# A change to a kernel

A Trainium2 kernel in raw Bass. Each change is traced through the code before it is run; then its result is given, and at the end why.

## The inputs

From the reference program:

~~~python
kernel_name = 'mk_vit_tower_cls_d1_tok_img1024_r4_7c8c5a'
~~~

The reference program's inputs, by name, type and shape:

~~~text
x: float32 [8, 64, 256, 4]
cls_tok: float32 [1, 1, 256]
L0_tok_Wq_w: float32 [64, 64]
L0_tok_Wq_b: float32 [64]
L0_tok_Wk_w: float32 [64, 64]
L0_tok_Wk_b: float32 [64]
L0_tok_Wv_w: float32 [64, 64]
L0_tok_Wv_b: float32 [64]
L0_tok_w_bias: float32 [256, 256]
L0_tok_out_w: float32 [256, 256]
L0_tok_out_b: float32 [256]
L0_tok_ln_g: float32 [256]
L0_tok_ln_b: float32 [256]
L0_tok_local_mask: bool [256, 256]
L0_attn_Wq: float32 [256, 256]
L0_attn_Wk: float32 [256, 256]
L0_attn_Wv: float32 [256, 256]
L0_attn_Wb: float32 [16, 256]
L0_attn_Wo: float32 [256, 256]
L0_attn_conv_q: float32 [256, 4]
L0_attn_conv_k: float32 [256, 4]
L0_attn_conv_v: float32 [256, 4]
L0_attn_o_norm_w: float32 [16]
L0_ffn_Wg: float32 [8, 256]
L0_ffn_W1: float32 [8, 512, 256]
L0_ffn_W2: float32 [8, 512, 256]
L0_ffn_W3: float32 [8, 256, 512]
~~~

## The kernel

This version passes the check below. Parts that the changes do not touch are left out, as marked.

~~~python
from contextlib import ExitStack
import concourse.bass as bass
from concourse import mybir
F32 = mybir.dt.float32
I32 = mybir.dt.int32
U32 = mybir.dt.uint32
BF16 = mybir.dt.bfloat16
U8 = mybir.dt.uint8
ALU = mybir.AluOpType
ACT = mybir.ActivationFunctionType
AX = mybir.AxisListType.X
ds = bass.ds
P = 128
B, F, L, H, D = 8, 64, 256, 4, 64
C = H * F
T = L + 1
NH, HD = 16, C // 16
TAPS = 4
RING = 16
PART = RING // 2
E, FF, TOPK = 8, 512, 2
CJ = C // P
FJ = FF // P
TT = L // P
NTILE = B * TT + 1
# ... lines 26 to 28 left out
ROW = C + 2
REGION = B * T + P
EPS_LN = 1e-5
# ... lines 32 to 34 left out
class Steps:
    def __init__(self, eng, sem):
        self.eng, self.sem, self.base, self.n = eng, sem, 0, 0
    def mark(self, ins):
        ins.then_inc(self.sem, 1)
        self.n += 1
        return self.base + self.n
    def link(self, ins):
        self.eng.wait_ge(self.sem, self.mark(ins))
# ... lines 44 to 56 left out
def vit_block(nc, x_ch, x_tok, cls_tok, tWq, tWk, tWv, tbq, tbk, tbv, w_bias, mask, out_w, out_b, ln_g, ln_b,
              aWq, aWk, aWv, aWb, aWo, conv_q, conv_k, conv_v, o_norm, Wg, W1, W2, W3, out):
    with ExitStack() as ctx:
        def sb(name, shape, dt=F32):
            return ctx.enter_context(nc.sbuf_tensor(name, shape, dt))
        def sem(name):
            return ctx.enter_context(nc.semaphore(name))
        expert_in = nc.dram_tensor("expert_in", [E * REGION, ROW], F32).ap()
        pair_out = nc.dram_tensor("pair_out", [TOPK * (NTILE * P + 1), C], F32).ap()
        ident = sb("ident", [P, P])
        ones = sb("ones", [P, P])
        before = sb("before", [P, P])
        bdq = sb("bdq", [P, P])
        bdkv = sb("bdkv", [P, 2, P])
        neg_bq = sb("neg_bq", [P, 1])
        kv_bias = sb("kv_bias", [P, 2, 2, D])
        ew = sb("ew", [P, 2, L])
        wmask8 = sb("wmask8", [P, 2, L], U8)
        wmask = sb("wmask", [P, 2, L])
# ... lines 76 to 78 left out
        lnb = sb("lnb", [P, C])
# ... lines 80 to 89 left out
        x1T = big[:, 0:CJ * B * T].rearrange("p (j b t) -> p j b t", j=CJ, b=B)
        squares = big[:, 0:HD * T].rearrange("p (d t) -> p d t", d=HD)
        nbk = squares
        x2 = big[:, :].rearrange("p (n c) -> p n c", c=ROW)
# ... lines 94 to 121 left out
        xtok = lent(0, [2, TT, C])
        kvb = lent(1024, [2, CJ, L])
        ekv = lent(2048, [2, 2, 2, C])
# ... lines 125 to 127 left out
        hs = lent(6144, [TT, C])
        x1 = lent(6656, [2, TT, C])
        x1c = lent(7680, [C])
        pre = cut(0, [3, T + TAPS - 1])
# ... lines 132 to 135 left out
        squares_q = cut(0, [HD, T])
        vL = cut(WORK - HD * T, [HD, T])
        qS = cut(0, [RING, HD, HD])
        prod = cut(4096, [2, HD, HD + 1])
        outer = cut(4640, [HD, HD])
        S = cut(4896, [HD, HD])
        u = cut(5152, [HD])
        pairs = wqkv[:, 0:2, :, :].rearrange("p w j (m d) -> p (w j m d)", d=HD)[:, 0:PART * HD * 8].rearrange(
            "p (t m d) -> p t m d", t=PART, m=HD)
        fours = wqkv[:, 2, :, :].rearrange("p j c -> p (j c)").rearrange("p (t m d) -> p t m d", t=PART, m=HD)
        eights = outw[:, 0, :].rearrange("p (t m d) -> p t m d", t=PART, m=HD)
# ... lines 147 to 151 left out
        xsT = cut(4612, [2, C])
# ... lines 153 to 155 left out
        ys = cut(7684, [2, C])
        got = cut(0, [NTILE, TOPK, C])
        stats = sb("stats", [P, 2, 2, 6])
        mv = sb("mv", [P, 2, TT, 2])
# ... lines 160 to 165 stand in the diff
        top = sb("top", [P, NTILE, 8])
        topi = sb("topi", [P, NTILE, 8], U32)
        topf = sb("topf", [P, NTILE, TOPK])
        iota_e = sb("iota_e", [P, E])
        iota_t = sb("iota_t", [P, NT])
        hot = sb("hot", [P, TOPK, NTILE, E])
# ... lines 172 to 175 left out
        token2 = sb("token2", [P, NTILE])
# ... lines 177 to 183 left out
        slot = sb("slot", [P, TOPK, NTILE], U32)
        zslot = sb("zslot", [P, E], I32)
        gate = sb("gate", [P, TOPK, NTILE])
        gexp = sb("gexp", [P, NTILE])
# ... lines 188 to 198 left out
        kvp = [ps[:, n, :].rearrange("p (j c) -> p j c", j=CJ) for n in range(2)]
        qp = ps[:, 2, :].rearrange("p (j l) -> p j l", j=CJ)
        ndp = [ps[:, 3 + n, :].rearrange("p (w l) -> p w l", w=2) for n in range(2)]
# ... lines 202 to 207 stand in the diff
        ld_down = sem("ld_down")
        zslot_ready = sem("zslot_ready")
        zeroed = sem("zeroed")
        near_step = sem("near_step")
        near_ready = sem("near_ready")
# ... lines 213 to 218 left out
        ew_ready = sem("ew_ready")
        wm_ready = sem("wm_ready")
# ... lines 221 to 233 left out
        x1T_ready = sem("x1T_ready")
        c_ready = sem("c_ready")
        qkv_ready = sem("qkv_ready")
        taken = sem("taken")
        pad_ready = sem("pad_ready")
# ... lines 239 to 247 left out
        var_ready = sem("var_ready")
        rstd_ready = sem("rstd_ready")
# ... lines 250 to 252 left out
        scan_step = sem("scan_step")
# ... lines 254 to 282 left out
        ht_ready = sem("ht_ready")
        hidT_ready = sem("hidT_ready")
        y2_ready = sem("y2_ready")
# ... lines 286 to 312 stand in the diff
        for n, (w, c) in enumerate(((aWk, conv_k), (aWq, conv_q), (aWv, conv_v))):
            attn_loads += [(wqkv[:, n, :, :], w.rearrange("(a p) t -> p a t", p=P)),
# ... lines 315 to 321 stand in the diff
                          (w2[:, e, :, :], W2[e].rearrange("(a p) f -> p a f", p=P))]
        N_FFN = 16 * len(ffn_loads)
        def ge(eng, s, v):
            if not (isinstance(v, int) and v <= 0):
                eng.wait_ge(s, v)
        def apart(eng, s, v):
            if not isinstance(v, int):
                v = eng.to_reg(v)
                eng.wait_ge(ld_small, N_SMALL)
# ... lines 331 to 333 left out
        def _(sp):
            def load_x(b):
                sp.dma_start(xT[:, b.slot, :, :], x_ch[ds(b.n, 1), :, :].rearrange("o (a p) l -> p (o a) l", p=P)
                             ).then_inc(x_loaded[b.slot], 16)
# ... lines 338 to 348 stand in the diff
            def reload_x(b):
                ge(sp, q_ready, b.n - 1)
                ge(sp, h_taken, b.n - 1)
                load_x(b)
            reload_x(fixed(2))
            for b in range(B):
                if b + 3 < B:
                    reload_x(fixed(b + 3))
                for n in range(6):
                    if n == 3:
                        sp.wait_ge(taken, 7 * b + 7)
                        sp.dma_start(betaL[b * NH:(b + 1) * NH, :], bet[0:NH, b % 2, :]).then_inc(brelay[b % 2], 16)
                    w, m = n // 2, n % 2
                    at = b * NH + m * (P // HD)
                    dst = vL[at:at + P // HD, :, :] if w == 2 else kq[at:at + P // HD, w, :, :]
                    sp.wait_ge(act_ready, 6 * b + n + 1)
                    sp.dma_start(dst, act_[:, n % 3, :]).then_inc(relay[n % 3], 16)
            for dst, src in ffn_loads:
                sp.dma_start(dst, src).then_inc(ld_ffn, 16)
            for b in range(B):
                if b == 0:
                    sp.wait_ge(o_ready, 1)
                if b >= 2:
                    sp.wait_ge(p_ready, b - 1)
                    sp.wait_ge(oc_ready, b - 1)
                for m in range(CJ):
                    at = b * NH + m * (P // HD)
                    sp.dma_start(oT[:, b % 2, m, :], kq[at:at + P // HD, 1, :, :]).then_inc(oT_loaded[b % 2], 16)
            for s in range(2):
                sp.wait_ge(oT_loaded[s], 32 * (B // 2))
            for e in range(E):
                sp.dma_start(w3[:, e, :, :], W3[e].rearrange("(a p) c -> p a c", p=P)).then_inc(ld_down, 16)
            sp.wait_ge(pool_const, 10)
            sp.wait_ge(zslot_ready, 1)
            for e in range(E):
                row = sp.value_load(zslot[0:1, e:e + 1], min_val=0, max_val=E * REGION - P)
                sp.dma_start(expert_in[ds(row, P), :], zero_rows).then_inc(zeroed, 16)
            sp.wait_ge(etab_ready, 1)
            sp.wait_ge(zeroed, 16 * E)
            sp.wait_ge(scattered, 16 * TOPK * NTILE)
            def load_tile(j):
                row = sp.value_load(row_i[0:1, ds(j.n, 1)], min_val=0, max_val=E * REGION - P)
                sp.dma_start(xs[:, j.slot, :], expert_in[ds(row, P), :]).then_inc(xs_loaded[j.slot], 16)
            load_tile(fixed(0))
            load_tile(fixed(1))
            with sp.Fori(0, (NT - 2) // 2) as i:
                for j in pair(i)[:2]:
                    sp.wait_ge(xst_ready, j.n - 1)
                    sp.wait_ge(pair_ready, j.n - 1)
                    load_tile(j)
            for s in range(2):
                sp.wait_ge(ys_stored[s], 16 * (NT // 2))
            flat = pair_out[:, :].rearrange("(t k) c -> t (k c)", k=TOPK)
            for b in range(B):
                at = 1 + TT * P * b
                sp.dma_start(got[:, TT * b:TT * (b + 1), :, :].rearrange("p n k c -> p n (k c)"),
                             flat[at:at + TT * P, :].rearrange("(n p) c -> p n c", p=P)).then_inc(got_loaded[b], 16)
# ... lines 406 to 412 stand in the diff
                else:
                    sp.dma_start(out[:, 0, :], h[0:B, NTILE - 1, :]).then_inc(stored, 16)
            sp.wait_ge(stored, 16 * (B + 1))
        @block.gpsimd
        def _(pool):
# ... lines 418 to 420 left out
            nc.gpsimd.memset(eps_ln[:, :], EPS_LN).then_inc(pool_const, 1)
            nc.gpsimd.memset(ones[:, :], 1.0).then_inc(pool_const, 1)
            st.link(nc.gpsimd.memset(ident[:, :], 0.0))
            nc.gpsimd.affine_select(out=ident[:, :], in_=ident[:, :], compare_op=ALU.not_equal, fill=1.0,
# ... lines 425 to 434 left out
            st.link(nc.gpsimd.iota(token2[:, :], pattern=[[TOPK * P, NTILE]], base=TOPK, channel_multiplier=TOPK,
# ... lines 436 to 439 left out
            def newton(y, v, t, ready):
                st.link(nc.gpsimd.tensor_tensor(t, y, y, ALU.mult))
                step = st.mark(nc.gpsimd.tensor_tensor(t, v, t, ALU.mult))
                apart(pool, pool_step, step)
                st.link(nc.gpsimd.tensor_scalar(t, t, -0.5, 1.5, ALU.mult, ALU.add))
                nc.gpsimd.tensor_tensor(y, y, t, ALU.mult).then_inc(ready, 1)
            def rsqrt(number, n=TT, rows=P):
                v, y, t = newv[0:rows, 0:n], rstd[0:rows, 0, 0:n], newt[0:rows, 0:n]
                apart(pool, var_ready, number + 1)
                step = st.mark(nc.gpsimd.tensor_scalar(v, mv[0:rows, 0, 0:n, 1], EPS_LN, None, ALU.add))
                apart(pool, pool_step, step)
                st.link(nc.gpsimd.tensor_scalar(y.bitcast(I32), v.bitcast(I32), -0.5, float(SEED), ALU.mult, ALU.add))
                for k in range(3):
                    st.link(nc.gpsimd.tensor_tensor(t, y, y, ALU.mult))
                    step = st.mark(nc.gpsimd.tensor_tensor(t, v, t, ALU.mult))
                    apart(pool, pool_step, step)
                    st.link(nc.gpsimd.tensor_scalar(t, t, -0.5, 1.5, ALU.mult, ALU.add))
                    last = nc.gpsimd.tensor_tensor(y, y, t, ALU.mult)
                    if k < 2:
                        st.link(last)
                last.then_inc(rstd_ready, 1)
            def mix(b):
                pool.wait_ge(x_loaded[b.slot], 32 * b.half + 32)
                nc.gpsimd.tensor_tensor(xtok[:, b.slot, :, :], xtok[:, b.slot, :, :],
                                        outb[:, :].unsqueeze(1).to_broadcast([P, TT, C]),
                                        ALU.add).then_inc(xb_ready, 1)
                for lt in range(2):
                    pool.wait_ge(ek_ready, 2 * b.n + (lt + 1))
                    nc.gpsimd.tensor_tensor(
                        ekv[:, b.slot, lt, 0, :].rearrange("p (j c) -> p j c", j=CJ),
                        ekv[:, b.slot, lt, 1, :].rearrange("p (j c) -> p j c", j=CJ),
                        kvb[:, lt, :, P:2 * P], ALU.mult).then_inc(ekv_ready, 1)
            def turn(b, prev):
                if b is not None:
                    mix(b)
# ... lines 475 to 482 stand in the diff
                turn(fixed(n), fixed(n - 1))
            base, per = st.n, st.n - start_of
            with pool.Fori(0, (B - PEEL) // 2) as i:
# ... lines 486 to 492 left out
            newton(root[:, :], sumsq[:, :], roott[:, :], root_ready)
            G = nc.gpsimd.tensor_tensor
            def read_S(t, n):
                apart(pool, scan_step, 8 * t + 8)
                q_t = kq[:, 1, :, ds(t, 1)].rearrange("p d o -> p (o d)")
                G(qS[:, n % RING, :, :], S, q_t.unsqueeze(1).to_broadcast([P, HD, HD]), ALU.mult).then_inc(q_read, 1)
            def sum_piece(t, n):
# ... lines 500 to 507 left out
                if k < 4:
                    x, y = slice(at + 2 * k, at + 2 * k + 2), slice(2 * k, 2 * k + 2)
                    last = G(pairs[:, y], qS[:, x, :, 0:8], qS[:, x, :, 8:16], ALU.add)
                elif k < 6:
                    y = slice(4 * k - 16, 4 * k - 12)
                    last = G(fours[:, y], pairs[:, y, :, 0:4], pairs[:, y, :, 4:8], ALU.add)
                elif k == 6:
                    last = G(eights, fours[:, :, :, 0:2], fours[:, :, :, 2:4], ALU.add)
                else:
                    o = kq[:, 1, :, ds(t - (2 * PART - 1), PART)].rearrange("p m t -> p t m")
                    last = G(o, eights[:, :, :, 0], eights[:, :, :, 1], ALU.add)
# ... lines 519 to 526 left out
                    read_S(i * RING + (n + RING), n)
                    sum_piece(i * RING + (n + RING), n)
            read_S(T - 1, 0)
            pool.wait_ge(root_near, 2)
# ... lines 531 to 549 stand in the diff
                        rows = P if n < NTILE - 1 else B
                        for k in range(TOPK):
                            nc.gpsimd.indirect_dma_start(
                                out=expert_in, out_offset=bass.IndirectOffsetOnAxis(ap=slot[0:rows, k, n:n + 1], axis=0),
                                in_=x2[0:rows, n, :], in_offset=None).then_inc(scattered, 16)
# ... lines 555 to 559 left out
                    in_=ys[:, j.slot, :], in_offset=None).then_inc(ys_stored[j.slot], 16)
            results_out(fixed(0))
            results_out(fixed(1))
# ... lines 563 to 568 stand in the diff
                act.wait_ge(norm_step, n + 1)
# ... lines 570 to 582 stand in the diff
                    ge(act, nd_ready, 2 * b.n - 2)
                    nc.scalar.activation(ekv[:, b.slot, lt, 1, :].rearrange("p (j c) -> p j c", j=CJ),
                                         kvb[:, lt, :, 0:P], ACT.Exp).then_inc(ek_ready, 1)
                act.wait_ge(q_ready, b.n + 1)
                ge(act, y_ready, b.n)
                nc.scalar.activation(eq[:, :, :], qp, ACT.Exp, bias=neg_bq[:, 0:1], scale=-1.0).then_inc(eq_ready, 1)
            def mix_back(b):
                act.wait_ge(tr_ready, b.n + 1)
                nc.scalar.copy(x1T[:, :, ds(b.n, 1), 1:T].rearrange("p j o t -> p j (o t)"), trp
                               ).then_inc(x1T_ready, 1)
            def unit_in(b, n):
# ... lines 594 to 597 left out
                nc.scalar.copy(pre[:, n % 3, TAPS - 1:], bank)
                ge(act, act_ready, 6 * b.n + (n - 2))
                nc.scalar.mul(conv[:, n % 3, :], bank, taps[:, w, m, 3:4]).then_inc(taken, 1)
# ... lines 601 to 604 left out
            def beta_out(b):
                act.wait_ge(qkv_ready, 7 * b.n + 7)
                ge(act, brelay[b.slot], 16 * b.half)
                nc.scalar.copy(bet[0:NH, b.slot, :], ps[0:NH, 6 + b.slot, 0:T]).then_inc(taken, 1)
            def turn(b, prev, old):
                if old is not None:
                    for n in range(3):
                        unit_in(old, n)
                if b is not None:
                    mix_front(b)
                if old is not None:
# ... lines 616 to 620 left out
                    for n in range(3, 6):
                        unit_out(old, n)
                if prev is not None:
# ... lines 624 to 629 stand in the diff
            with act.Fori(0, (B - PEEL) // 2) as i:
                older, prev, one, two = around(i)
                turn(one, prev, older)
# ... lines 633 to 640 left out
            nc.scalar.activation(betaL[:, :], betaL[:, :], ACT.Exp, scale=-1.0).then_inc(beta_exp, 1)
# ... lines 642 to 646 left out
            def put_v(t, n):
                ge(act, scan_step, 8 * t - 12 if n >= 2 else 0)
                nc.scalar.activation(prod[:, n % 2, :, HD:HD + 1], vL[:, :, ds(t, 1)], ACT.Copy,
# ... lines 650 to 663 left out
            def near_rsqrt(b):
                rows, w = (P, TT) if b < B else (B, 1)
                act.wait_ge(var_ready, 2 * B + 2 + b)
                y = rstd[0:rows, b % 2, 0:w]
                nc.scalar.activation(y, mv[0:rows, b % 2, 0:w, 1], ACT.Ln, bias=eps_ln[0:rows, 0:1]
                                     ).then_inc(near_step, 1)
                act.wait_ge(near_step, b + 1)
                nc.scalar.activation(y, y, ACT.Exp, scale=-0.5).then_inc(near_ready, 1)
            near_rsqrt(0)
            for n in range(B + 1):
# ... lines 674 to 679 left out
                nc.scalar.copy(x2T[:, :, 0:w, 0:rows],
# ... lines 681 to 683 left out
            nc.scalar.activation(gexp[:, :], gexp[:, :], ACT.Exp).then_inc(ge_ready, 1)
            def transposed_in(j):
                act.wait_ge(xst_ready, j.n + 1)
                ge(act, gt_ready, j.n - 1)
                nc.scalar.copy(xsT[:, j.slot, :], ps[:, 4, 0:C]).then_inc(xsT_ready, 1)
# ... lines 689 to 692 left out
            def transposed_hidden(j):
                act.wait_ge(ht_ready, j.n + 1)
                ge(act, y2_ready, j.n - 1)
                nc.scalar.copy(hidT[:, j.slot, :], ps[:, 5, :]).then_inc(hidT_ready, 1)
            def result(j):
                act.wait_ge(y2_ready, j.n + 1)
                ge(act, ys_stored[j.slot], 16 * j.half)
                nc.scalar.copy(ys[:, j.slot, :], ps[:, 6, 0:C]).then_inc(ys_ready, 1)
            def turn(j, last, coming):
                silu(j)
                if last is not None:
                    transposed_hidden(last)
                if coming is not None:
                    transposed_in(coming)
                if last is not None:
# ... lines 708 to 714 left out
                for k in range(1, 5):
                    turn(tiles[k], tiles[k - 1], tiles[k + 1])
            for n in range(NT - 4, NT):
# ... lines 718 to 723 stand in the diff
            V = nc.vector
            def variance(src, n, rows=P, s=0):
                for t in range(n):
                    last = st.mark(V.bn_stats(stats[0:rows, 0, t, :], src(t)))
                apart(dve, dve_step, last)
                for t in range(n):
                    last = V.bn_aggr(mv[0:rows, s, t, :], stats[0:rows, 0, t, :])
                    if t < n - 1:
# ... lines 732 to 750 stand in the diff
                    ge(dve, ekv_ready, 2 * b.n + (lt - 1))
                    V.tensor_tensor(kvb[:, lt, :, :], kvp[lt],
                                    kv_bias[:, :, :, :].rearrange("p w r d -> p (w r d)").unsqueeze(1)
                                    .to_broadcast([P, CJ, 2 * P]), ALU.add).then_inc(kvb_ready, 1)
            def mixed(b):
                dve.wait_ge(eq_ready, b.n + 1)
                ge(dve, h_ready, b.n - 1)
                for j in range(CJ):
                    dve.wait_ge(nd_ready, 2 * b.n + (j + 1))
                    last = st.mark(V.scalar_tensor_tensor(out=den1[:, j, :], in0=eq[:, j, :], scalar=1.0,
                                                          in1=ndp[j][:, 1, :], op0=ALU.add, op1=ALU.mult))
                dve.wait_ge(dve_step, last)
                st.link(V.reciprocal(den1[:, :, :], den1[:, :, :]))
                for j in range(CJ):
                    last = V.tensor_tensor(yT[:, b.slot, j, :], ndp[j][:, 0, :], den1[:, j, :], ALU.mult)
                    if j == 0:
                        st.mark(last)
                last.then_inc(y_ready, 1)
            def first_variance(b):
                dve.wait_ge(h_ready, b.n + 1)
                dve.wait_ge(xb_ready, b.n + 1)
                V.tensor_tensor(hs[:, :, :], outp, xtok[:, b.slot, :, :], ALU.add).then_inc(h_taken, 1)
                dve.wait_ge(h_taken, b.n + 1)
                variance(lambda t: hs[:, t, :], TT)
            def h_tile(b, t):
                return h[:, ds(2 * b.n + t, 1), :].rearrange("p o c -> p (o c)")
            def first_norm(b):
                st.link(normed(2 * b.n + 1, lambda t: hs[:, t, :], lambda t: hs[:, t, :], TT))
                st.link(V.tensor_tensor(hs[:, :, :], hs[:, :, :], lng[:, :].unsqueeze(1).to_broadcast([P, TT, C]),
                                        ALU.mult))
                ht = h[:, ds(2 * b.n, TT), :]
                step = st.mark(V.tensor_tensor(ht, hs[:, :, :], lnb[:, :].unsqueeze(1).to_broadcast([P, TT, C]),
                                               ALU.add))
                apart(dve, dve_step, step)
                variance(lambda t: h_tile(b, t), TT)
            def second_norm(b):
                ge(dve, tr_ready, b.n - 1)
                normed(2 * b.n + 2, lambda t: x1[:, b.slot, t, :], lambda t: h_tile(b, t), TT).then_inc(x1_ready, 1)
            def convolve(b, half):
                units = range(3 * half, 3 * half + 3)
                steps = {}
                for k in (2, 1, 0):
                    for n in units:
                        if k == 2:
                            dve.wait_ge(taken, 7 * b.n + (n + 1))
                        else:
                            dve.wait_ge(dve_step, steps[n])
                        c = conv[:, n % 3, :]
                        last = V.scalar_tensor_tensor(out=c, in0=pre[:, n % 3, k:T + k],
                                                      scalar=taps[:, n // 2, n % 2, k:k + 1],
                                                      in1=c, op0=ALU.mult, op1=ALU.add)
                        if k:
                            steps[n] = st.mark(last)
                        else:
                            last.then_inc(conv_ready, 1)
            def turn(b, prev, old):
                if prev is not None:
                    mixed(prev)
                if b is not None:
                    keys_values(b)
                if prev is not None:
                    first_variance(prev)
                if old is not None:
                    convolve(old, 0)
                if prev is not None:
                    first_norm(prev)
                if old is not None:
                    convolve(old, 1)
# ... lines 819 to 824 stand in the diff
                start_of = st.n
                turn(fixed(n), fixed(n - 1), fixed(n - 2))
            base, per = st.n, st.n - start_of
# ... lines 828 to 836 left out
            st.link(V.tensor_scalar(betaL[:, :], betaL[:, :], 1.0, None, ALU.add))
            V.reciprocal(betaL[:, :], betaL[:, :]).then_inc(beta_ready, 1)
            dve.wait_ge(beta_ready, 1)
            st.link(V.tensor_scalar(nbeta[:, :], betaL[:, :], -1.0, None, ALU.mult))
            dve.wait_ge(sq_ready, 1)
            V.tensor_reduce(sumsq[:, :], squares.rearrange("p d t -> p t d"), AX, ALU.add).then_inc(sum_ready, 1)
# ... lines 843 to 845 left out
            st.link(V.tensor_reduce(eps_q[:, :], squares_q.rearrange("p d t -> p t d"), AX, ALU.add))
            st.link(V.tensor_scalar(eps_q[:, :], eps_q[:, :], EPS * EPS, EPS * HD, ALU.max, ALU.mult))
            dve.wait_ge(root_ready, 1)
            st.link(V.tensor_tensor(nbeta[:, :], nbeta[:, :], root[:, :], ALU.mult))
            step = st.mark(V.tensor_tensor(nbk, kq[:, 0, :, :], nbeta[:, :].unsqueeze(1).to_broadcast([P, HD, T]),
                                           ALU.mult))
            dve.wait_ge(dve_step, step)
            st.link(V.tensor_tensor(kq[:, 0, :, :], kq[:, 0, :, :], root[:, :].unsqueeze(1).to_broadcast([P, HD, T]),
# ... lines 854 to 868 stand in the diff
                    dve.wait_ge(scan_step, 8 * t + (i + 1))
# ... lines 870 to 877 stand in the diff
                    dve.wait_ge(scan_step, 8 * t + (i + 5))
                    V.tensor_tensor(S[:, m, :], S[:, m, :], outer[:, m, :], ALU.add).then_inc(scan_step, 1)
            step(0, 0, True)
# ... lines 881 to 883 left out
            for t, n in ((T - 1 - PART, PART), (T - 1, 1)):
                dve.wait_ge(q_read, t + n)
                last = V.tensor_reduce(kq[:, 1, :, t:t + n].rearrange("p m t -> p t m"),
                                       qS[:, t % RING:t % RING + n, :, :], AX, ALU.add).then_inc(o_done, 1)
            dve.wait_ge(o_sq, 2)
            st.link(V.tensor_reduce(sumsq[:, :], squares.rearrange("p d t -> p t d"), AX, ALU.add))
            V.scalar_tensor_tensor(out=sumsq[:, :], in0=sumsq[:, :], scalar=1.0 / HD, in1=eps_q[:, :],
                                   op0=ALU.mult, op1=ALU.add).then_inc(norm_step, 1)
            dve.wait_ge(root_ready, 2)
            V.tensor_tensor(kq[:, 1, :, :], kq[:, 1, :, :], root[:, :].unsqueeze(1).to_broadcast([P, HD, T]),
                            ALU.mult).then_inc(o_ready, 1)
            V.tensor_scalar(wo[:, :, :], wo[:, :, :], onw[:, 0:1], None, ALU.mult).then_inc(wo_ready, 1)
            def residual(b):
                rows, w = (P, TT) if b < B else (B, 1)
                dve.wait_ge(p_ready, b + 1)
                acc = ps[:, b % 2, :].rearrange("p (t c) -> p t c", t=TT)
# ... lines 900 to 908 stand in the diff
                tiles = slice(2 * b, 2 * b + w)
                dve.wait_ge(sc_ready, b + 1)
                V.tensor_copy(scores[0:rows, tiles, :],
                              ps[0:rows, 4 + b % 2, 0:w * E].rearrange("p (t e) -> p t e", t=w)).then_inc(sc_taken, 1)
                dve.wait_ge(sc_taken, b + 1)
                for n in range(2 * b, 2 * b + w):
                    last = st.mark(V.max(top[0:rows, n, :], scores[0:rows, n, :]))
                dve.wait_ge(dve_step, last)
                for n in range(2 * b, 2 * b + w):
                    last = st.mark(V.max_index(topi[0:rows, n, :], top[0:rows, n, :], scores[0:rows, n, :]))
                dve.wait_ge(dve_step, last)
                st.link(V.tensor_copy(topf[0:rows, tiles, :], topi[0:rows, tiles, 0:TOPK]))
                for k in range(TOPK):
                    last = st.mark(V.tensor_tensor(hot[0:rows, k, tiles, :],
                                                   topf[0:rows, tiles, k:k + 1].to_broadcast([rows, w, E]),
                                                   iota_e[0:rows, :].unsqueeze(1).to_broadcast([rows, w, E]),
                                                   ALU.is_equal))
                st.mark(V.tensor_copy(x2[0:rows, tiles, C + 1], topf[0:rows, tiles, 0]))
                if b == B:
                    last = st.mark(V.memset(hots[:, b % 2, 0:w, :], 0.0))
                dve.wait_ge(dve_step, last)
                V.tensor_tensor(hots[0:rows, b % 2, 0:w, :], hot[0:rows, 0, tiles, :], hot[0:rows, 1, tiles, :],
                                ALU.add).then_inc(hot_ready, 1)
            def slots(b):
                rows, w = (P, TT) if b < B else (B, 1)
                tiles = slice(2 * b, 2 * b + w)
                bank = ps[:, 6 + b % 2, 0:(TT + 1) * E].rearrange("p (t e) -> p t e", e=E)
                dve.wait_ge(rank_ready, b + 1)
                V.tensor_tensor(place[:, 0:w, :], bank[:, 0:w, :],
                                tot[:, b, :].unsqueeze(1).to_broadcast([P, w, E]), ALU.add).then_inc(place_ready, 1)
                V.tensor_tensor(tot[:, b + 1, :], tot[:, b, :], bank[:, TT, :], ALU.add).then_inc(place_ready, 1)
                dve.wait_ge(place_ready, 2 * b + 2)
                last = st.mark(V.tensor_tensor(pick[0:rows, :, 0:w, :], hot[0:rows, :, tiles, :],
                                               place[0:rows, 0:w, :].unsqueeze(1).to_broadcast([rows, TOPK, w, E]),
                                               ALU.mult))
                dve.wait_ge(dve_step, last)
                st.link(V.tensor_reduce(slotf[0:rows, :, 0:w], pick[0:rows, :, 0:w, :], AX, ALU.add))
                V.tensor_copy(slot[0:rows, :, tiles], slotf[0:rows, :, 0:w]).then_inc(slot_ready, 1)
            V.memset(top[:, NTILE - 1, :], 0.0)
# ... lines 948 to 967 left out
            for e in range(E):
                st.link(V.tensor_tensor(start[:, e + 1:e + 2], start[:, e:e + 1], ntile_f[:, e:e + 1], ALU.add))
            def by_tile(v):
                return v.unsqueeze(1).to_broadcast([P, NT, E])
            tiles = iota_t[:, :].unsqueeze(2).to_broadcast([P, NT, E])
            step = st.mark(V.tensor_tensor(cmp[:, :, :], tiles, by_tile(start[:, 0:E]), ALU.is_ge))
            st.mark(V.tensor_tensor(tile_row[:, :, :], tiles, by_tile(start[:, 0:E]), ALU.subtract))
            dve.wait_ge(dve_step, step)
            st.mark(V.tensor_reduce(etab_f[:, :], cmp[:, :, :], AX, ALU.add))
            st.mark(V.tensor_tensor(sel[:, :, 0:E - 1], cmp[:, :, 0:E - 1], cmp[:, :, 1:E], ALU.subtract))
            st.link(V.tensor_copy(sel[:, :, E - 1], cmp[:, :, E - 1]))
            st.link(V.scalar_tensor_tensor(out=tile_row[:, :, :], in0=tile_row[:, :, :], scalar=float(P),
                                           in1=by_tile(count[:, :]), op0=ALU.mult, op1=ALU.min))
            st.link(V.tensor_tensor(tile_row[:, :, :], tile_row[:, :, :], by_tile(region[:, :]), ALU.add))
            st.link(V.tensor_tensor(tile_row[:, :, :], tile_row[:, :, :], sel[:, :, :], ALU.mult))
            st.mark(V.tensor_reduce(row_f[:, :], tile_row[:, :, :], AX, ALU.add))
            st.link(V.tensor_scalar(etab_f[:, :], etab_f[:, :], -1.0, None, ALU.add))
            st.mark(V.tensor_copy(row_i[:, :], row_f[:, :]))
# ... lines 986 to 988 left out
            st.link(V.tensor_scalar(gate[:, 0, :], gexp[:, :], 1.0, None, ALU.add))
            st.link(V.reciprocal(gate[:, 0, :], gate[:, 0, :]))
            st.link(V.tensor_tensor(gate[:, 1, :], gexp[:, :], gate[:, 0, :], ALU.mult))
            def pairs_of(j):
                dve.wait_ge(xs_loaded[j.slot], 16 * j.half + 16)
                V.tensor_tensor(other[:, j.slot:j.slot + 1], xs[:, j.slot, C + 1:C + 2], etab_f[:, ds(j.n, 1)],
# ... lines 995 to 997 left out
                V.tensor_tensor(pair_id[:, j.slot:j.slot + 1], other[:, j.slot:j.slot + 1],
                                xs[:, j.slot, C:C + 1], ALU.add).then_inc(pair_ready, 1)
            def gated(j):
# ... lines 1001 to 1004 left out
                V.tensor_tensor(hid[:, j.slot, :], sil, ps[:, 2 + j.slot, :], ALU.mult).then_inc(hid_ready, 1)
# ... lines 1006 to 1008 left out
                for j in pair(i)[:2]:
                    gated(j)
            for b in range(B + 1):
# ... lines 1012 to 1037 stand in the diff
                    ge(pe, kvb_ready, 2 * b.n + (lt - 1))
                    for j in range(CJ):
                        last = mm(kvp[lt][:, j, :], xT[:, b.slot, j, lt * P:(lt + 1) * P],
                                  bdkv[:, :, :].rearrange("p w c -> p (w c)"), start=True, stop=True)
# ... lines 1042 to 1046 left out
            def sums(b):
                pe.wait_ge(ekv_ready, 2 * b.n + 2)
                ge(pe, y_ready, b.n)
                for j in range(CJ):
                    for w in range(2):
                        for s in range(2):
                            last = mm(ndp[j][:, w, :], ekv[:, b.slot, s, w, j * P:(j + 1) * P], ew[:, s, :],
                                      start=(s == 0), stop=(s == 1))
                    last.then_inc(nd_ready, 1)
            def project(b):
                pe.wait_ge(y_ready, b.n + 1)
                ge(pe, x1T_ready, b.n + 1)
# ... lines 1059 to 1063 left out
            def turn_x1(b):
                pe.wait_ge(x1_ready, b.n + 1)
                for t in range(TT):
                    for j in range(CJ):
                        last = nc.tensor.transpose(trp[:, j, t * P:(t + 1) * P], x1[:, b.slot, t, j * P:(j + 1) * P],
                                                   ident[:, :])
                last.then_inc(tr_ready, 1)
            def proj(b, units):
                rhs = [x1T[:, j, ds(b.n, 1), :].rearrange("p o t -> p (o t)") for j in range(CJ)]
# ... lines 1073 to 1082 left out
            def turn(b, prev, old, coming):
                if old is not None:
                    pe.wait_ge(x1T_ready, old.n + 2)
                    proj(old, range(0, 3))
                if prev is not None:
                    project(prev)
                if b is not None:
                    if isinstance(b.n, int) and b.n == 0:
                        pe.wait_ge(ew_ready, 1)
                    sums(b)
                if old is not None:
                    proj(old, range(3, 7))
                if coming is not None:
# ... lines 1096 to 1103 stand in the diff
                turn(fixed(n), fixed(n - 1), fixed(n - 2), fixed(n + 1) if n < PEEL - 1 else None)
            with pe.Fori(0, (B - PEEL) // 2) as i:
                older, prev, one, two = around(i)
# ... lines 1107 to 1111 left out
            def attn_out(b):
# ... lines 1113 to 1118 left out
                for t in range(w):
                    for m in range(CJ):
                        lhsT = oT[:, b % 2, m, 1 + t * P:1 + (t + 1) * P] if b < B else oTc[:, m, :]
                        last = mm(ps[0:rows, b % 2, t * C:(t + 1) * C], lhsT, wo[:, m, :],
                                  start=(m == 0), stop=(m == CJ - 1))
                last.then_inc(p_ready, 1)
            def score(b):
# ... lines 1126 to 1128 left out
                for t in range(w):
                    for j in range(CJ):
                        last = nc.tensor.transpose(
                            ps[:, 2 + b % 2, :].rearrange("p (j t r) -> p j t r", j=CJ, t=TT)[:, j, t, 0:rows],
                            x2[0:rows, 2 * b + t, j * P:(j + 1) * P], ident[0:rows, 0:rows])
# ... lines 1134 to 1163 left out
            pe.wait_ge(ld_ffn, N_FFN)
# ... lines 1165 to 1256 left out
~~~

## The check

Each version is built for the chip and then run in the instruction-level simulator with its race detector on. The run must end, and the outputs must be finite and agree with the reference within bounds. A version can fail by a data race, a semaphore race, a deadlock, NaN or inf, wrong values, a read of memory that it has not written, or a refusal by the build. The simulator fills memory that was never written with NaN and refuses most reads of bytes that still belong to an earlier tile.

## Change 1, to the kernel above

~~~diff
--- before.py
+++ after.py
@@ -160,6 +160,8 @@
         rstd = sb("rstd", [P, 2, TT])
         newv = sb("newv", [P, TT])
         newt = sb("newt", [P, TT])
+        var_eps = sb("var_eps", [P, 2, TT])
+        refined = sb("refined", [P, 2, TT])
         eps_ln = sb("eps_ln", [P, 1])
         cst = sb("cst", [P, 10])
         scores = sb("scores", [P, NTILE, E])
@@ -202,6 +204,7 @@
         outp = ps[:, 5, :].rearrange("p (t c) -> p t c", t=TT)
         trp = ps[:, 5, :].rearrange("p (j t) -> p j t", j=CJ)
         clp = ps[:, 7, 0:CJ * B].rearrange("p (j b) -> p j b", j=CJ)
+        ld_first = sem("ld_first")
         ld_small = sem("ld_small")
         ld_attn = sem("ld_attn")
         ld_ffn = sem("ld_ffn")
@@ -286,27 +289,29 @@
         ys_ready = sem("ys_ready")
         ys_stored = [sem(f"ys_stored{s}") for s in range(2)]
         got_loaded = [sem(f"got_loaded{n}") for n in range(B + 1)]
-        fin_ready = sem("fin_ready")
+        share_ready = sem("share_ready")
+        half_ready = sem("half_ready")
+        fin_ready = [sem(f"fin_ready{s}") for s in range(2)]
         stored = sem("stored")
         dve_step = sem("dve_step")
         act_step = sem("act_step")
         pool_step = sem("pool_step")
-        N_SMALL, N_ATTN, N_FFN = 0, 0, 0
         small_loads = [
             (bdq[0:F, 0:D], tWq), (bdq[F:P, D:P], tWq),
             (bdkv[0:F, 0, 0:D], tWk), (bdkv[F:P, 0, D:P], tWk),
             (bdkv[0:F, 1, 0:D], tWv), (bdkv[F:P, 1, D:P], tWv)]
+        first_loads = small_loads + [
+            (neg_bq[0:D, :], tbq), (neg_bq[D:P, :], tbq),
+            (h[0:B, NTILE - 1, :], cls_tok.partition_broadcast(B))]
+        for r in range(2):
+            first_loads += [(kv_bias[:, 0, r, :], tbk.partition_broadcast(P)),
+                            (kv_bias[:, 1, r, :], tbv.partition_broadcast(P))]
         plain_loads = [
-            (neg_bq[0:D, :], tbq), (neg_bq[D:P, :], tbq),
             (ew[:, :, :], w_bias.rearrange("(a p) t -> p a t", p=P)),
             (wmask8[:, :, :], mask.rearrange("(a p) t -> p a t", p=P)),
             (outw[:, :, :], out_w.rearrange("(a p) t -> p a t", p=P)),
             (outb[:, :], out_b.partition_broadcast(P)), (lng[:, :], ln_g.partition_broadcast(P)),
-            (lnb[:, :], ln_b.partition_broadcast(P)),
-            (h[0:B, NTILE - 1, :], cls_tok.partition_broadcast(B))]
-        for r in range(2):
-            plain_loads += [(kv_bias[:, 0, r, :], tbk.partition_broadcast(P)),
-                            (kv_bias[:, 1, r, :], tbv.partition_broadcast(P))]
+            (lnb[:, :], ln_b.partition_broadcast(P))]
         attn_loads = [(wb[:, :, :], aWb.rearrange("(a p) t -> p a t", p=P)),
                       (wo[:, :, :], aWo.rearrange("(a p) t -> p a t", p=P)),
                       (wg[:, :, :], Wg.rearrange("(a p) t -> p a t", p=P))]
@@ -315,7 +320,7 @@
                            (taps[:, n, :, :], c.rearrange("(a p) t -> p a t", p=P))]
         for r in range(P // HD):
             attn_loads.append((onw[r * HD:(r + 1) * HD, :], o_norm))
-        N_SMALL, N_ATTN = 16 * (len(small_loads) + len(plain_loads)), 16 * len(attn_loads)
+        N_FIRST, N_SMALL, N_ATTN = 16 * len(first_loads), 16 * len(plain_loads), 16 * len(attn_loads)
         ffn_loads = []
         for e in range(E):
             ffn_loads += [(w1[:, e, :, :], W1[e].rearrange("(a p) f -> p a f", p=P)),
@@ -338,11 +343,9 @@
                 sp.dma_start(xtok[:, b.slot, :, :], x_tok[ds(b.n, 1), :, :].rearrange("o (a p) c -> p (o a) c", p=P)
                              ).then_inc(x_loaded[b.slot], 16)
             load_x(fixed(0))
-            for dst, src in plain_loads:
-                sp.dma_start(dst, src).then_inc(ld_small, 16)
             sp.wait_ge(blocks0, 2)
-            for dst, src in small_loads:
-                sp.dma_start(dst, src).then_inc(ld_small, 16)
+            for dst, src in first_loads:
+                sp.dma_start(dst, src).then_inc(ld_first, 16)
             load_x(fixed(1))
             for dst, src in attn_loads:
                 sp.dma_start(dst, src).then_inc(ld_attn, 16)
@@ -406,7 +409,7 @@
             sp.dma_start(got[0:B, NTILE - 1, :, :].rearrange("p k c -> p (k c)"),
                          flat[1 + TT * P * B:1 + TT * P * B + B, :]).then_inc(got_loaded[B], 16)
             for b in range(B + 1):
-                sp.wait_ge(fin_ready, b + 1)
+                sp.wait_ge(fin_ready[b % 2], b // 2 + 1)
                 if b < B:
                     sp.dma_start(out[b, 1:T, :].rearrange("(n p) c -> p n c", p=P),
                                  h[:, TT * b:TT * (b + 1), :]).then_inc(stored, 16)
@@ -475,8 +478,8 @@
                 if prev is not None:
                     rsqrt(2 * prev.n + 1)
                     rsqrt(2 * prev.n + 2)
+            rsqrt(0, 1, B)
             pool.wait_ge(ld_small, N_SMALL)
-            rsqrt(0, 1, B)
             turn(fixed(0), None)
             for n in range(1, PEEL):
                 start_of = st.n
@@ -531,19 +534,10 @@
             newton(root[:, :], sumsq[:, :], roott[:, :], root_ready)
             st.link(nc.gpsimd.tensor_copy(x2[:, :, C], token2[:, :]))
             nc.gpsimd.memset(zero_rows, 0.0).then_inc(pool_const, 1)
-            def refine(b):
-                rows, w = (P, TT) if b < B else (B, 1)
-                v = newv[0:rows, 0:w]
-                pool.wait_ge(var_ready, 2 * B + 2 + b)
-                st.link(nc.gpsimd.tensor_scalar(v, mv[0:rows, b % 2, 0:w, 1], EPS_LN, None, ALU.add))
-                pool.wait_ge(near_ready, b + 1)
-                newton(rstd[0:rows, b % 2, 0:w], v, newt[0:rows, 0:w], rstd_ready)
             for b in range(B + 4):
                 if b < B:
                     pool.wait_ge(oT_loaded[b % 2], 32 * (b // 2 + 1))
                     nc.gpsimd.tensor_copy(oTc[:, :, b], oT[:, b % 2, :, 0]).then_inc(oc_ready, 1)
-                if b <= B:
-                    refine(b)
                 if b >= 3:
                     pool.wait_ge(slot_ready, b - 2)
                     for n in range(TT * (b - 3), min(TT * (b - 2), NTILE)):
@@ -563,6 +557,11 @@
             with pool.Fori(0, (NT - 2) // 2) as i:
                 for j in pair(i)[:2]:
                     results_out(j)
+            for b in range(1, B, 2):
+                pool.wait_ge(share_ready, b + 1)
+                pool.wait_ge(half_ready, 2 * b + 2)
+                nc.gpsimd.tensor_tensor(h[:, 2 * b:2 * b + 2, :], h[:, 2 * b:2 * b + 2, :],
+                                        got[:, 2 * b:2 * b + 2, 1, :], ALU.add).then_inc(fin_ready[1], 1)
         @block.scalar
         def _(act):
             def near_root(n):
@@ -570,13 +569,11 @@
                 nc.scalar.activation(root[:, :], sumsq[:, :], ACT.Ln).then_inc(act_step, 1)
                 act.wait_ge(act_step, n + 2)
                 nc.scalar.activation(root[:, :], root[:, :], ACT.Exp, scale=-0.5).then_inc(root_near, 1)
-            act.wait_ge(ld_small, N_SMALL)
-            act.wait_ge(wm_ready, 1)
-            nc.scalar.activation(ew[:, :, :], ew[:, :, :], ACT.Exp).then_inc(ew_ready, 1)
+            for dst, src in plain_loads:
+                act.dma_start(dst, src).then_inc(ld_small, 16)
+            act.wait_ge(ld_first, N_FIRST)
             nc.scalar.mul(neg_bq[:, :], neg_bq[:, :], -1.0).then_inc(act_step, 1)
             act.wait_ge(act_step, 1)
-            act.wait_ge(c_ready, 2)
-            nc.scalar.copy(x1T[:, :, :, 0], clp).then_inc(x1T_ready, 1)
             def mix_front(b):
                 for lt in range(2):
                     act.wait_ge(kvb_ready, 2 * b.n + (lt + 1))
@@ -624,6 +621,10 @@
                     mix_back(prev)
             act.wait_ge(pad_ready, 1)
             turn(fixed(0), None, None)
+            act.wait_ge(wm_ready, 1)
+            nc.scalar.activation(ew[:, :, :], ew[:, :, :], ACT.Exp).then_inc(ew_ready, 1)
+            act.wait_ge(c_ready, 2)
+            nc.scalar.copy(x1T[:, :, :, 0], clp).then_inc(x1T_ready, 1)
             turn(fixed(1), fixed(0), None)
             for n in range(2, PEEL):
                 turn(fixed(n), fixed(n - 1), fixed(n - 2))
@@ -718,6 +719,12 @@
                 turn(fixed(n), fixed(n - 1), fixed(n + 1) if n < NT - 1 else None)
             transposed_hidden(fixed(NT - 1))
             result(fixed(NT - 1))
+            for b in range(B + 1):
+                rows, w = (P, TT) if b < B else (B, 1)
+                act.wait_ge(got_loaded[b], 16)
+                for n in range(2 * b, 2 * b + w):
+                    last = nc.scalar.mul(got[0:rows, n, 1, :], got[0:rows, n, 1, :], gate[0:rows, 1, n:n + 1])
+                last.then_inc(share_ready, 1)
         @block.vector
         def _(dve):
             st = Steps(dve, dve_step)
@@ -732,19 +739,14 @@
                         st.mark(last)
                 last.then_inc(var_ready, 1)
             def normed(number, dst, src, n, rows=P, s=0):
-                dve.wait_ge(rstd_ready, number + 1)
+                if number is not None:
+                    dve.wait_ge(rstd_ready, number + 1)
                 for t in range(n):
                     last = V.tensor_scalar(dst(t), src(t), mv[0:rows, s, t, 0:1], rstd[0:rows, s, t:t + 1],
                                            ALU.subtract, ALU.mult)
                 return last
-            def layer_norm(number, dst, src, n, rows=P):
-                variance(src, n, rows)
-                return normed(number, dst, src, n, rows)
-            V.memset(pre[:, :, 0:TAPS - 1], 0.0).then_inc(pad_ready, 1)
-            dve.wait_ge(ld_small, N_SMALL)
-            st.link(V.tensor_copy(wmask[:, :, :], wmask8[:, :, :]))
-            V.tensor_tensor(ew[:, :, :], ew[:, :, :], wmask[:, :, :], ALU.mult).then_inc(wm_ready, 1)
-            layer_norm(0, lambda t: x1c[0:B, :], lambda t: h[0:B, NTILE - 1, :], 1, B).then_inc(c_ready, 1)
+            dve.wait_ge(ld_first, N_FIRST)
+            variance(lambda t: h[0:B, NTILE - 1, :], 1, B)
             def keys_values(b):
                 for lt in range(2):
                     dve.wait_ge(kv_ready, 2 * b.n + (lt + 1))
@@ -819,6 +821,10 @@
                 if prev is not None:
                     second_norm(prev)
             turn(fixed(0), None, None)
+            normed(0, lambda t: x1c[0:B, :], lambda t: h[0:B, NTILE - 1, :], 1, B).then_inc(c_ready, 1)
+            dve.wait_ge(ld_small, N_SMALL)
+            st.link(V.tensor_copy(wmask[:, :, :], wmask8[:, :, :]))
+            V.tensor_tensor(ew[:, :, :], ew[:, :, :], wmask[:, :, :], ALU.mult).then_inc(wm_ready, 1)
             turn(fixed(1), fixed(0), None)
             dve.wait_ge(ld_attn, N_ATTN)
             for n in range(2, PEEL):
@@ -854,15 +860,16 @@
                                     ALU.mult))
             V.memset(S, 0.0).then_inc(scan_ready, 1)
             dve.wait_ge(scan_ready, 1)
-            halves = [slice(0, HD // 2), slice(HD // 2, HD)]
-            wide = [P, HD // 2, HD]
+            CUT = HD // 2 - 1
+            halves = [slice(0, CUT), slice(CUT, HD)]
+            wide = [[P, CUT, HD], [P, HD - CUT, HD]]
             def step(t, n, first=False):
                 bk_t = nbk[:, :, ds(t, 1)].rearrange("p d o -> p (o d)")
                 k_t = kq[:, 0, :, ds(t, 1)].rearrange("p d o -> p (o d)")
                 for i, m in enumerate(halves):
                     if not first:
                         dve.wait_ge(scan_step, 8 * t + (i - 1))
-                    V.tensor_tensor(prod[:, n, m, 0:HD], S[:, m, :], bk_t.unsqueeze(1).to_broadcast(wide),
+                    V.tensor_tensor(prod[:, n, m, 0:HD], S[:, m, :], bk_t.unsqueeze(1).to_broadcast(wide[i]),
                                     ALU.mult).then_inc(scan_step, 1)
                 dve.wait_ge(bv_put, t + 1)
                 for i, m in enumerate(halves):
@@ -870,8 +877,8 @@
                     V.tensor_reduce(u[:, m], prod[:, n, m, :], AX, ALU.add).then_inc(scan_step, 1)
                 for i, m in enumerate(halves):
                     dve.wait_ge(scan_step, 8 * t + (i + 3))
-                    V.tensor_tensor(outer[:, m, :], u[:, m].unsqueeze(2).to_broadcast(wide),
-                                    k_t.unsqueeze(1).to_broadcast(wide), ALU.mult).then_inc(scan_step, 1)
+                    V.tensor_tensor(outer[:, m, :], u[:, m].unsqueeze(2).to_broadcast(wide[i]),
+                                    k_t.unsqueeze(1).to_broadcast(wide[i]), ALU.mult).then_inc(scan_step, 1)
                 if not first:
                     dve.wait_ge(q_read, t)
                 for i, m in enumerate(halves):
@@ -900,9 +907,16 @@
                 st.link(V.tensor_tensor(h[0:rows, 2 * b:2 * b + w, :], h[0:rows, 2 * b:2 * b + w, :],
                                         acc[0:rows, 0:w, :], ALU.add))
                 variance(lambda t: h[0:rows, 2 * b + t, :], w, rows, b % 2)
+                dve.wait_ge(var_ready, 2 * B + 2 + b)
+                st.link(V.tensor_scalar(var_eps[0:rows, b % 2, 0:w], mv[0:rows, b % 2, 0:w, 1], EPS_LN, None, ALU.add))
             def norm(b):
                 rows, w = (P, TT) if b < B else (B, 1)
-                normed(2 * B + 1 + b, lambda t: x2[0:rows, 2 * b + t, 0:C], lambda t: h[0:rows, 2 * b + t, :], w, rows,
+                y, v, t = (a[0:rows, b % 2, 0:w] for a in (rstd, var_eps, refined))
+                dve.wait_ge(near_ready, b + 1)
+                st.link(V.tensor_tensor(t, y, y, ALU.mult))
+                st.link(V.scalar_tensor_tensor(out=t, in0=t, scalar=-0.5, in1=v, op0=ALU.mult, op1=ALU.mult))
+                st.link(V.scalar_tensor_tensor(out=y, in0=t, scalar=1.5, in1=y, op0=ALU.add, op1=ALU.mult))
+                normed(None, lambda t: x2[0:rows, 2 * b + t, 0:C], lambda t: h[0:rows, 2 * b + t, :], w, rows,
                        b % 2).then_inc(x2_ready, 1)
             def best(b):
                 rows, w = (P, TT) if b < B else (B, 1)
@@ -1012,26 +1026,18 @@
                 rows, w = (P, TT) if b < B else (B, 1)
                 dve.wait_ge(got_loaded[b], 16)
                 for n in range(2 * b, 2 * b + w):
-                    last = st.mark(V.scalar_tensor_tensor(out=h[0:rows, n, :], in0=got[0:rows, n, 0, :],
-                                                          scalar=gate[0:rows, 0, n:n + 1], in1=h[0:rows, n, :],
-                                                          op0=ALU.mult, op1=ALU.add))
-                dve.wait_ge(dve_step, last)
-                for n in range(2 * b, 2 * b + w):
-                    last = V.scalar_tensor_tensor(out=h[0:rows, n, :], in0=got[0:rows, n, 1, :],
-                                                  scalar=gate[0:rows, 1, n:n + 1], in1=h[0:rows, n, :],
-                                                  op0=ALU.mult, op1=ALU.add)
-                    if n < 2 * b + w - 1:
-                        st.mark(last)
-                last.then_inc(fin_ready, 1)
+                    last = V.scalar_tensor_tensor(out=h[0:rows, n, :], in0=got[0:rows, n, 0, :],
+                                                  scalar=gate[0:rows, 0, n:n + 1], in1=h[0:rows, n, :],
+                                                  op0=ALU.mult, op1=ALU.add).then_inc(half_ready, 1)
+                if b % 2 == 0:
+                    dve.wait_ge(share_ready, b + 1)
+                    dve.wait_ge(half_ready, 2 * b + w)
+                    V.tensor_tensor(h[0:rows, 2 * b:2 * b + w, :], h[0:rows, 2 * b:2 * b + w, :],
+                                    got[0:rows, 2 * b:2 * b + w, 1, :], ALU.add).then_inc(fin_ready[0], 1)
         @block.tensor
         def _(pe):
             mm = nc.tensor.matmul
             pe.wait_ge(pool_const, 9)
-            pe.wait_ge(c_ready, 1)
-            for j in range(CJ):
-                last = nc.tensor.transpose(clp[:, j, :], x1c[0:B, j * P:(j + 1) * P], ident[0:B, 0:B])
-            last.then_inc(c_ready, 1)
-            pe.wait_ge(ld_small, N_SMALL)
             def front(b):
                 pe.wait_ge(x_loaded[b.slot], 32 * b.half + 32)
                 for lt in range(2):
@@ -1096,8 +1102,14 @@
                     front(coming)
                 if prev is not None:
                     turn_x1(prev)
+            pe.wait_ge(ld_first, N_FIRST)
             front(fixed(0))
+            pe.wait_ge(c_ready, 1)
+            for j in range(CJ):
+                last = nc.tensor.transpose(clp[:, j, :], x1c[0:B, j * P:(j + 1) * P], ident[0:B, 0:B])
+            last.then_inc(c_ready, 1)
             turn(fixed(0), None, None, fixed(1))
+            pe.wait_ge(ld_small, N_SMALL)
             turn(fixed(1), fixed(0), None, fixed(2))
             pe.wait_ge(ld_attn, N_ATTN)
             for n in range(2, PEEL):
~~~

### Trace

1. Hunks in order, no judgement.
   - Allocation adds `var_eps` and `refined`, both [P, 2, TT].
   - Semaphores: `ld_first`, `share_ready` and `half_ready` are new, and `fin_ready` becomes a pair.
   - Load lists: `first_loads` takes the blocks, `neg_bq`, the CLS row of `h` and `kv_bias`. `plain_loads` keeps six loads. `N_FIRST` is new and `N_SMALL` changes.
   - SP issues `first_loads`; `plain_loads` leave SP. The store waits on `fin_ready[b % 2]`.
   - Pool: `rsqrt(0, 1, B)` moves ahead of the `ld_small` wait, `refine` is removed, and odd-batch final adds are new.
   - ACT issues `plain_loads`. The `ew` Exp and the `clp` copy move after `turn(fixed(0), None, None)`. A `got` scaling loop is added at the end.
   - DVE start: the `pre` memset, the mask work and `layer_norm` are removed. `variance` stays at the start; `normed(0, ...)` and the mask work come after turn 0.
   - DVE scan: halves of 7 and 9 rows. DVE norm: the Newton step is done on DVE. DVE finish: split with Pool.
   - PE: `front(fixed(0))` runs before the CLS transpose, and the `ld_small` wait moves after turn 0.

2. Load counts. `first_loads` holds 6 + 3 + 4 = 13 entries, so `N_FIRST` = 208. `plain_loads` holds `ew`, `wmask8`, `outw`, `outb`, `lng`, `lnb`, so `N_SMALL` = 96. SP issues the first list, ACT the second, each once, with 16 per load. The block loads still follow `sp.wait_ge(blocks0, 2)`. Both totals are full counts, which the Trainium skill's DMA page requires before all data can be called landed.

3. Who reads the first loads before their wait? DVE waits `ld_first` before `variance` on the CLS row and before `kv_bias` in `keys_values`. PE waits it before `front(fixed(0))`, which reads `bdkv`. ACT waits it before negating `neg_bq`. Each reader has its own wait.

4. Who reads the later loads? Pool waits `ld_small` before `mix`, which reads `outb`. DVE waits it before reading `wmask8`, and before turn 1 uses `lng` and `lnb`. PE reads `ew` in `sums(0)` behind `pe.wait_ge(ew_ready, 1)`. That Exp follows `wm_ready`, which follows the DVE `ld_small` wait. This chain orders the data, provided every engine gets that far.

5. CLS path. DVE variance raises `var_ready` to 1, and Pool `rsqrt(0, 1, B)` waits for 1 and raises `rstd_ready` to 1. DVE turn 0 runs only `keys_values(0)`, which leaves `mv` alone, then `normed(0, ...)` waits `rstd_ready` 1 and raises `c_ready` to 1. PE transposes into bank 7 and raises it to 2. Before that, `front(0)` writes banks 0 to 2, disjoint from bank 7.

6. Now the block removed from the start of DVE. It contained `V.memset(pre[:, :, 0:TAPS - 1], 0.0).then_inc(pad_ready, 1)`. Its companion wait is on ACT: `act.wait_ge(pad_ready, 1)`, printed as a context line just before `turn(fixed(0), None, None)`. Does another hunk put the memset or the increment back? The added DVE lines are the `ld_first` wait, `variance`, `normed`, the mask copy and the mask product, incrementing `var_ready`, `c_ready`, `dve_step` and `wm_ready`. The added Pool lines increment `fin_ready[1]` and, in the moved `rsqrt(0, 1, B)`, `pool_step` and `rstd_ready`. The added ACT lines increment `ld_small` and `share_ready`. No added line names `pad_ready`.

7. Could an unchanged unseen line increment it? Some Pool and DVE lines are left out and cannot be inspected. In the printed code the only increment of `pad_ready` was the removed memset, and one increment exactly met a wait of 1. A second producer would have made that wait ambiguous in the passing version. The printed lines therefore leave the semaphore at 0.

8. Following the stop by hand. ACT issues six loads, passes `ld_first` at 208, scales `neg_bq`, passes `act_step` 1, and stops at `pad_ready` >= 1 with value 0. PE finishes `front(0)` and DVE produces `kvb_ready`, but ACT never reaches `mix_front(0)`, so `ek_ready` stays 0.
   - Pool stops inside `mix(0)` at `ek_ready` >= 1.
   - DVE passes `normed(0)` and the mask product, then in turn 1 `mixed(0)` waits `eq_ready` >= 1, which ACT owes.
   - PE passes the CLS transpose and stops at `ew_ready` >= 1.
   - SP reaches a wait on `act_ready` or earlier and stops.
   No engine can release ACT. This is independent of schedule. The missing zeros in `pre` would matter as unwritten memory only if ACT passed.

9. Refinement on DVE. `variance` numbers: 1 for CLS, 16 for the two norms of eight batches, then residual b gives 18 + b, and the wait `2 * B + 2 + b` is 18 + b. The algebra is t = y*y, t = -0.5*t*v, y = (t + 1.5)*y, the proper Newton step. Each dependent step is linked, and ACT's estimate is covered by `near_ready` b + 1. The `normed(None, ...)` call no longer needs `rstd_ready`.

10. Scan split. CUT is 7, so the halves are rows 0:7 and 7:16, and `wide` shapes are 7 and 9 rows. Product, reduce and outer use matching slices, and the increments stay two per phase, eight per step. Shapes agree.

11. Final sum. `half_ready` after batch b < 8 is 2b + 2, and after b = 8 it is 17; waits are `2 * b + w` and `2 * b + 2`. `share_ready` waits b + 1 against one increment per batch from ACT. `fin_ready[0]` takes batches 0, 2, 4, 6, 8 and `fin_ready[1]` takes 1, 3, 5, 7; SP waits `b // 2 + 1`. DVE reads `got` plane 0 while ACT rewrites plane 1, disjoint bytes. `gate` is linked on DVE before the expert work whose results ACT needs through `got_loaded`. This closes.

12. Weighing. The orphaned `act.wait_ge(pad_ready, 1)` is met first, in the opening phase and on every schedule; a read of unwritten `pre` padding lies behind it and is never reached. The loads, norm, scan and final split show no earlier fault. The forecast is that ACT waits for ever and the run ends in deadlock.

Verdict before the run: it deadlocks (chance of passing: 3 in 100).

### Result

The version deadlocked.

~~~text
DeadlockException: Deadlock detected!
simulate(): machine quiescent with 17 timeline(s) still parked — deadlock:
  core 0 I-1663: parked on SemWait { wait: SyncWait { sync_type: semaphore, id: 135, ant_name: Some("pad_ready"), wait_mode: sem_ge_imm, wait_value: Some(1), wait_reg: None }, receive_overhead_ns: 4 }
  core 0 I-2510: parked on SemWait { wait: SyncWait { sync_type: semaphore, id: 124, ant_name: Some("eq_ready"), wait_mode: sem_ge_imm, wait_value: Some(1), wait_reg: None }, receive_overhead_ns: 11 }
  core 0 I-4465: parked on SemWait { wait: SyncWait { sync_type: semaphore, id: 116, ant_name: Some("ew_ready"), wait_mode: sem_ge_imm, wait_value: Some(1), wait_reg: None }, receive_overhead_ns: 12 }
  core 0 I-562: parked on SemWait { wait: SyncWait { sync_type: semaphore, id: 122, ant_name: Some("ek_ready"), wait_mode: sem_ge_imm, wait_value: Some(1), wait_reg: None }, receive_overhead_ns: 35 }
[cut]
~~~

## Trying a fix

Steps 6 to 8 found this fault. I-1663 is parked on `pad_ready` >= 1; the parks on `eq_ready`, `ew_ready` and `ek_ready` follow from it, and the message is cut after them. A repair can restore both the zeroed padding and its increment, at the former DVE start.

~~~diff
--- before.py
+++ after.py
@@ -746,4 +746,5 @@
                                            ALU.subtract, ALU.mult)
                 return last
+            V.memset(pre[:, :, 0:TAPS - 1], 0.0).then_inc(pad_ready, 1)
             dve.wait_ge(ld_first, N_FIRST)
             variance(lambda t: h[0:B, NTILE - 1, :], 1, B)
~~~

The memset waits for nothing, so `pad_ready` reaches 1, ACT enters `turn(fixed(0), None, None)`, and `convolve` finds zeros in the three padding columns. The line stands where the passing version had it, so it adds no space and no new count. The risk is a second fault behind the stop: the reordered opening, the Newton step on DVE, the uneven scan halves or the split final sum. Their printed counts close by hand; left-out lines keep some doubt. Chance of passing: 84 in 100.

The patched version passed the check.

The patched version passed, which confirms that the restored line clears the stop and that nothing behind it fails the check; it was not run on a chip. The patch cures the fault by restoring the padding's printed writer with its increment. Of the change it gives up the deletion of that line alone. The same line could stand later on DVE, after `variance` and before its `turn(fixed(0), None, None)` (not run), so the try asked for more than is needed in placing it at the former DVE start. No run tested the other hunks alone.

## Why change 1 failed

The rule comes from the code: a wait for at least 1 on a semaphore that starts at 0 needs an increment that does not depend on anything that the waiting engine does after the wait. Before the change, the DVE memset of `pre[:, :, 0:TAPS - 1]` gave that increment and also wrote the bytes that `convolve` reads through `pre[:, n % 3, k:T + k]` for k below 3.

An increment alone would have left that padding without its printed writer (not run).

A chip would hang too. The Trainium skill's page on hangs names an unsatisfiable semaphore wait as a usual cause, and by the code nothing on a chip would raise this one.

The trace in hindsight. The forecast was right. Step 6 decided it, by pairing the deleted increment with the wait that stayed in context, and step 8 holds for the waits that the message prints. Its lists are incomplete as written: added DVE lines also raise `half_ready` and `fin_ready[0]`, and the ACT lines moved behind turn 0 raise `ew_ready` and `x1T_ready`. None of them names `pad_ready`, so its conclusion stands. Step 7 could not see the left-out lines. Its argument from an ambiguous wait is weaker than it sounds, since a second increment ordered after the wait, or after the counted one, would have been safe; the message itself shows that nothing raised `pad_ready` to 1. The missing padding noted in step 8 is cured by the same line. The patched version bears out steps 9 to 11 in the simulator only.

To carry over. When a change deletes an instruction that carries a `then_inc`, search the semaphore's name for waits that remain on any engine, and for later readers of the bytes that the instruction wrote.
